# A change to a kernel

A Trainium2 kernel in raw Bass. Each change is traced through the code before it is run; then its result is given, and at the end why.

## The inputs

From the reference program:

~~~python
kernel_name = 'mk_adaln_d1_jaxref_r4_8b40f5'
~~~

The reference program's inputs, by name, type and shape:

~~~text
L0_attn_x: float32 [4, 1024, 256]
L0_attn_Wq: float32 [256, 256]
L0_attn_bq: float32 [256]
L0_attn_Wk: float32 [256, 256]
L0_attn_bk: float32 [256]
L0_attn_Wv: float32 [256, 256]
L0_attn_bv: float32 [256]
L0_ffn_gate_w: float32 [256, 8]
L0_ffn_dense_1_w: float32 [8, 1024, 256]
L0_ffn_dense_1_b: float32 [8, 1024]
L0_ffn_dense_2_w: float32 [8, 256, 512]
L0_ffn_dense_2_b: float32 [8, 256]
L0_c: float32 [4, 256]
L0_wmod: float32 [256, 1536]
~~~

## The kernel

This version passes the check below. Parts that the changes do not touch are left out, as marked.

~~~python
import math
from contextlib import ExitStack
import numpy as np
import concourse.bass as bass
from concourse import mybir
ALU = mybir.AluOpType
ACT = mybir.ActivationFunctionType
F32 = mybir.dt.float32
BF16 = mybir.dt.bfloat16
FP16 = mybir.dt.float16
I32 = mybir.dt.int32
U32 = mybir.dt.uint32
AX_X = mybir.AxisListType.X
P = 128
BATCH, SEQ, D = 4, 1024, 256
TOKENS = BATCH * SEQ
KD = D // P
EXPERTS, HID = 8, 512
KF = HID // P
TOP_K = 2
BLK = 512
NBLK = TOKENS // BLK
TPB = BLK // P
TILES = TOKENS // P
PAIRS = TOKENS * TOP_K
PCOLS = PAIRS // P
SUB = 2
MT = SUB * P
MOE_TILES = PAIRS // MT + EXPERTS - 1
SLOT_COLS = SUB * MOE_TILES
ROW = 2 * D + 4
OUT_ROWS = TOKENS + SUB * P
# ... lines 33 to 57 left out
def adaln_moe_kernel(nc, x, wqkv, bqkv, gate_w, w1, b1, w2, b2, c_t, wmod, dft, idft, ident, tri, iota, ramp, out):
    place, order = psum_plan()
    ROT = 4
    h_scratch = nc.dram_tensor("h_scratch", (TOKENS, ROW), I32).ap()
    mod_tab = nc.dram_tensor("mod_tab", (BATCH, 4, D), I32).ap()
    x_blk = x.rearrange("(t j p) d -> t p j d", p=P, j=TPB)
    out_blk = out[0:TOKENS, :].rearrange("(t j p) d -> t p j d", p=P, j=TPB)
# ... lines 65 to 67 left out
    with ExitStack() as ctx:
        def sb(name, shape, dt=F32):
            return ctx.enter_context(nc.sbuf_tensor(name, shape, dt))
        def sem(name):
            return ctx.enter_context(nc.semaphore(name))
        def sems(name, n):
            return [sem(f"{name}{i}") for i in range(n)]
        w1_sb = sb("w1_sb", [P, 2, EXPERTS * KD * 2 * HID], FP16)
        w_stage = sb("w_stage", [P, 2, WCH])
        ident_sb = sb("ident_sb", [P, P])
        ident_h = sb("ident_h", [P, P], FP16)
        ident_sw = sb("ident_sw", [P, P])
        ident_neg = sb("ident_neg", [P, P], FP16)
        gb_bc = sb("gb_bc", [P, 2, D])
        gates = sb("gates", [P, TILES, EXPERTS])
        best = sb("best", [P, TILES, 8])
        best_i = sb("best_i", [P, TILES, 8], U32)
        iota_all = sb("iota_all", [P, P + 1])
        iota_sb = iota_all[:, 0:P]
# ... lines 87 to 91 left out
        def carve(n):
            cursor[0] += n
            assert cursor[0] <= REGION, cursor
            return region[:, cursor[0] - n:cursor[0]]
# ... lines 96 to 113 left out
        h2_parts = carve(TPB * D).bitcast(FP16).rearrange("p (j a d) -> p j a d", j=TPB, a=2)
        h2_rows = h2_parts.rearrange("p j a d -> p (j a d)").bitcast(I32).rearrange("p (j d) -> p j d", j=TPB)
        mod_bc = carve(BATCH * 3 * D).rearrange("p (b m d) -> p b m d", b=BATCH, m=3)
        NF = 2 * P + 1
# ... lines 118 to 120 left out
        gate_h = carve(KD * EXPERTS).bitcast(FP16).rearrange("p (a k e) -> p a k e", a=2, k=KD)
# ... lines 122 to 149 left out
        w2_sb = carve(EXPERTS * KF * D).bitcast(FP16).rearrange("p (a n) -> p a n", a=2)
        xg_raw = carve(XG * SUB * ROW)
        xg = xg_raw.bitcast(FP16).rearrange("p (s u d) -> p s u d", s=XG, u=SUB)
        xg_rows = xg_raw.bitcast(I32).rearrange("p (s u d) -> p s u d", s=XG, u=SUB)
        xg_t = carve(2 * SUB * D).bitcast(FP16).rearrange("p (s c n) -> p s c n", s=2, c=2 * KD)
        gs = carve(SUB * HID).rearrange("p (f n) -> p f n", f=KF)
        vv = carve(2 * SUB * HID).rearrange("p (s f n) -> p s f n", s=2, f=KF)
        hid = carve(2 * SUB * HID).bitcast(FP16).rearrange("p (s a f n) -> p s a f n", s=2, a=2, f=KF)
        b1_t = carve(EXPERTS * 2 * KF).rearrange("p (e a q) -> p e a q", e=EXPERTS, a=2)
        b2_bc = carve(EXPERTS * D)
        y_sb = w_stage[:, 1, 0:2 * SUB * D].rearrange("p (s u d) -> p s u d", s=2, u=SUB)
        gather_idx = carve(SLOT_COLS).bitcast(I32)
        scatter_idx = carve(SLOT_COLS).bitcast(I32)
        te_word = carve(SIX + 1).bitcast(I32)
        second = carve(SLOT_COLS)
        pw_now = carve(2 * SUB).rearrange("p (s u) -> p s u", s=2)
        te_cmp = carve(TE * EXPERTS).rearrange("p (i e) -> p i e", e=EXPERTS)
        perm = carve(3 * SLOT_COLS).rearrange("p (a i) -> p a i", a=3)
        tile_e = carve(TE)
        words = carve(SIX + 1)
        spare = carve(SUB)
        pw_tmp = carve(2 * TILES).rearrange("p (a t) -> p a t", a=2)
        pw_row = carve(4 * TILES).rearrange("p (t a) -> p t a", a=4)
# ... lines 173 to 179 stand in the diff
        ramp_i = ramp_sb[:, 0:P * PCOLS].rearrange("p (i c) -> p i c", c=PCOLS)
        ramp_c = ramp_sb[:, P * PCOLS:]
        C1 = 2 * TPB * (NBLK - 2)
        C2 = PCOLS - C1
        picked = carve(EXPERTS * (C1 + 2) // 2).bitcast(BF16)[:, 0:EXPERTS * (C1 + 1)].rearrange("p (e c) -> p e c", e=EXPERTS)
        keep = carve(EXPERTS * (C1 + 2) // 2).bitcast(BF16)[:, 0:EXPERTS * (C1 + 1)].rearrange("p (e c) -> p e c", e=EXPERTS)
        ahead = carve(EXPERTS * (C1 + 2) // 2).bitcast(BF16)[:, 0:EXPERTS * (C1 + 1)].rearrange("p (e c) -> p e c", e=EXPERTS)
        picked2 = carve(EXPERTS * (C2 + 2) // 2).bitcast(BF16)[:, 0:EXPERTS * (C2 + 1)].rearrange("p (e c) -> p e c", e=EXPERTS)
        keep2 = carve(EXPERTS * (C2 + 2) // 2).bitcast(BF16)[:, 0:EXPERTS * (C2 + 1)].rearrange("p (e c) -> p e c", e=EXPERTS)
        ahead2 = carve(EXPERTS * (C2 + 2) // 2).bitcast(BF16)[:, 0:EXPERTS * (C2 + 1)].rearrange("p (e c) -> p e c", e=EXPERTS)
        sel = carve(PCOLS * EXPERTS).rearrange("p (c e) -> p c e", e=EXPERTS)
        pick = carve(PCOLS)
        rank = carve(PCOLS)
        rank_i = carve(2 * PCOLS).bitcast(I32).rearrange("p (a c) -> p a c", a=2)
        rank_hi = carve(PCOLS)
        lo16 = carve(PCOLS // 2).bitcast(FP16)
        hi16 = carve(PCOLS // 2).bitcast(FP16)
        offset = carve(PCOLS)
        small = carve(6 * EXPERTS).rearrange("p (a e) -> p a e", e=EXPERTS)
        pcol1 = carve(2)
        assert cursor[0] <= extra_at, (cursor, extra_at)
        ps = ctx.enter_context(nc.psum_tensor("ps", [P, 8, 512], F32))
        TP, OUT, ROT0 = 0, 2, 4
        def rot(item):
            return ps[:, ROT0 + place[item] % ROT, :]
        c_in, sca_in, wmod_in, wraw_in, bq_in, ident_in, const_in, bias_in, mod_out, mod_in = (sem(n) for n in (
            "c_in sca_in wmod_in wraw_in bq_in ident_in const_in bias_in mod_out mod_in").split())
        x_in = sems("x_in", XS)
        x2_out, h2_out = sem("x2_out"), sem("h2_out")
        (sig_done, silu_done, sca_mm, sca_copied, sca_ready, pe_setup, act_setup, mod_mm, mod_copied, mod_ready, ga_ready,
         ln1_stats, ln1_agg, ln1_var, ln1_std, ln1_rstd, n_ready, tp_done, ht_ready, z_mm, z_ready, sq_ready,
         mag_ready, root_ready, eps_ready, den_ready, all_ready, rec_ready, rkv_ready, rq_ready, uk_ready,
         prod_ready, scan_ready, uq_ready, x1_ready, g_ready, nymm, ny_read, ny_absd, ny_rec, ny_unitd, ny_kvd,
         pre_mm, tot_read, ny_sum, ny_done, row_mm, row_ready, idft_done, x2_ready, ln2_stats,
         ln2_agg, ln2_var, ln2_std, ln2_rstd, h2_mid, h2_ready, tp2_done, h2t_ready, gate_mm, gate_ready) = (
            sem(n) for n in (
                "sig_done silu_done sca_mm sca_copied sca_ready pe_setup act_setup mod_mm mod_copied mod_ready ga_ready "
                "ln1_stats ln1_agg ln1_var ln1_std ln1_rstd n_ready tp_done ht_ready z_mm z_ready sq_ready "
                "mag_ready root_ready eps_ready den_ready all_ready rec_ready rkv_ready rq_ready uk_ready "
                "prod_ready scan_ready uq_ready x1_ready g_ready nymm ny_read ny_absd ny_rec ny_unitd ny_kvd "
# ... lines 220 to 228 stand in the diff
        w_in = sems("w_in", 4)
        iota_in, gb_in = sem("iota_in"), sem("gb_in")
        w_lo = sems("w_lo", 2)
        lo_mm, w_hi, gate_split, h2_hi, h2_lo, hid_hi, y_mid = (sem(n) for n in (
            "lo_mm w_hi gate_split h2_hi h2_lo hid_hi y_mid").split())
        gathered = sems("gathered", XG)
        xgt, scattered = sems("xgt", 2), sems("scattered", 2)
        pw_set, pw_ready, gb_out, pw_out, spare_out = (sem(n) for n in (
            "pw_set pw_ready gb_out pw_out spare_out").split())
        (up_g, up_v, gs_ready, gs_clip, v_ready, h_ready, hid_ready, down_done,
         y_ready, b1_ready) = (sem(n) for n in (
            "up_g up_v gs_ready gs_clip v_ready h_ready hid_ready down_done "
            "y_ready b1_ready").split())
        block = ctx.enter_context(nc.Block())
        def bank_free(e, item):
            n = place[item] - ROT
            if n >= 0:
                kind, t, i = order[n]
                s, v = {"z": (z_ready, 6 * t + i + 1), "ny": (ny_read, t + 1), "pre": (ny_sum, 2 * t + 2),
                        "gate": (gate_ready, t + 1), "row": (row_ready, t + 1)}[kind]
# ... lines 249 to 252 left out
        LAST = NBLK - 1
# ... lines 254 to 259 left out
        def load_weights(sp, n):
            if n in (18, 19):
                sp.wait_ge(prod_ready, 2 * NBLK)
            elif n >= 20:
                sp.wait_ge(w_lo[n % 2], 2 * (n // 2 - 1))
            elif n >= 2:
                sp.wait_ge(w_lo[n % 2], 2 * (n // 2))
# ... lines 267 to 275 left out
        def _(sp):
# ... lines 277 to 291 left out
            for t in range(LAST):
# ... lines 293 to 298 left out
                if t != 2 and b < BATCH:
                    sp.wait_ge(gb_in, 16 * (b // 2 + 1))
                    gain = gb_bc[:, b % 2, :].bitcast(I32).unsqueeze(1).to_broadcast([P, SEQ // P, D])
                    sp.dma_start(hs_gb[b], gain).then_inc(gb_out, 16)
                if t == BATCH + 1:
                    sp.dma_start(out[TOKENS:OUT_ROWS, :].rearrange("(u p) d -> p u d", p=P), gb_bc[:, 0:SUB, :]).then_inc(spare_out, 16)
# ... lines 305 to 309 left out
                else:
# ... lines 311 to 313 left out
                    sp.dma_start(ramp_sb, ramp.partition_broadcast(P)).then_inc(ramp_in, 16)
# ... lines 315 to 339 left out
        def _(pe):
            def transform_weights():
                pe.wait_ge(wraw_in, 32)
                for c in range(3):
                    for kd in range(KD):
                        for ke in range(KD):
                            mm = pe.matmul(ps[:, c * KD + kd, 0:NF], wraw[:, c, ke, kd * P:(kd + 1) * P],
                                           dft_sb[:, ke, :], start=(ke == 0), stop=(ke == KD - 1))
                        mm.then_inc(pe_setup, 1)
                scale_columns()
                pe.wait_ge(bq_in, 32)
                for r in range(3):
                    for ke in range(KD):
                        lhs = dft_sb[:, ke, r * P:(r + 1) * P] if r < 2 else alt_rep
                        mm = pe.matmul(ps[:, 6, 3 * r:3 * r + 3], lhs, bq_sb[:, ke, :],
                                       start=(ke == 0), stop=(ke == KD - 1))
                mm.then_inc(pe_setup, 1)
            def scale_columns():
                pe.wait_ge(sca_in, 16)
                pe.wait_ge(silu_done, 1)
                for w in range(2):
                    for kd in range(KD):
                        for ke in range(KD):
                            at = w * D + kd * P
                            mm = pe.matmul(ps[:, 7, (w * KD + kd) * BATCH:(w * KD + kd + 1) * BATCH],
                                           wmod_sb[:, ke, at:at + P], c_silu[:, ke, :],
                                           start=(ke == 0), stop=(ke == KD - 1))
                mm.then_inc(sca_mm, 1)
            def modulation_rows():
                pe.wait_ge(wmod_in, 16)
                for half in range(2):
                    for ke in range(KD):
                        mm = pe.matmul(ps[0:BATCH, OUT + half, :], c_silu[:, ke, :],
                                       wmod_sb[:, ke, (2 + 2 * half) * D:(4 + 2 * half) * D],
                                       start=(ke == 0), stop=(ke == KD - 1))
                    mm.then_inc(mod_mm, 1)
            def transpose_rows(src, t, done):
                for k in range(KD):
                    for j in range(TPB):
                        mm = pe.transpose(ps[:, TP + k, j * P:(j + 1) * P], src[:, j, k * P:(k + 1) * P],
                                          ident_sb[:])
                    mm.then_inc(done, 1)
            def project(t):
# ... lines 383 to 389 left out
                if t >= 1:
                    pe.wait_ge(w_lo[1], 2 * t)
# ... lines 392 to 395 left out
                for i in range(6):
                    c, r = i // 2, i % 2
                    bank_free(pe, ("z", t, i))
                    for k in range(KD):
                        mm = pe.matmul(rot(("z", t, i)), w_spec[:, c, k, r * P:(r + 1) * P], h_t[:, k, :],
                                       start=(k == 0), stop=(k == KD - 1))
                    mm.then_inc(z_mm, 1)
                bank_free(pe, ("ny", t, 0))
                for j in range(TPB):
                    for k in range(KD):
                        mm = pe.matmul(rot(("ny", t, 0))[:, 3 * j:3 * j + 3], h_t[:, k, j * P:(j + 1) * P],
                                       w_spec[:, :, k, 2 * P], start=(k == 0), stop=(k == KD - 1))
                mm.then_inc(nymm, 1)
# ... lines 409 to 416 left out
            def gate_rows(t):
                pe.wait_ge(h2_lo, t + 1)
                pe.wait_ge(ht_ready, KD * min(t + 4, NBLK))
                pe.wait_ge(w_lo[1], 2 * (t + 3))
                for k in range(KD):
                    bank = ps[:, TP + k, :].bitcast(FP16)
                    for a in (HI, LO):
                        for j in range(TPB):
                            mm = pe.transpose(bank[:, a * BLK + j * P:a * BLK + (j + 1) * P],
                                              h2_parts[:, j, a, k * P:(k + 1) * P], ident_h[:])
                    mm.then_inc(tp2_done, 1)
            def gate(t):
                pe.wait_ge(h2t_ready, KD * (t + 1))
                bank_free(pe, ("gate", t, 0))
                for j in range(TPB):
                    n = 0
                    for k in range(KD):
                        cols = h_t[:, k, :].bitcast(FP16)
                        for xa, wa in SPLIT:
                            mm = pe.matmul(rot(("gate", t, 0))[:, j * EXPERTS:(j + 1) * EXPERTS],
# ... lines 437 to 439 left out
                mm.then_inc(gate_mm, 1)
            def low_weights(t):
                pe.wait_ge(gate_split, 4)
                for i in range(4):
                    n, at = 2 * t + i // 2, (i % 2) * BLK
                    pe.wait_ge(w_hi, n + 1)
                    if i >= 2:
                        pe.wait_ge(w_lo[0], 2 * t + i - 1)
                    pe.matmul(ps[:, TP + i % 2, :], ident_sw[:], staged(n)[:, at:at + BLK], start=True, stop=False)
                    pe.matmul(ps[:, TP + i % 2, :], ident_neg[:], parts_of(n)[HI][:, at:at + BLK],
                              start=False, stop=True).then_inc(lo_mm, 1)
            def nyquist_row(t):
                pe.wait_ge(ny_done, t + 1)
                bank_free(pe, ("row", t, 0))
                for j in range(TPB):
                    mm = pe.transpose(rot(("row", t, 0))[0:1, j * P:(j + 1) * P], ny_g[:, j:j + 1], ident_sb[:])
                mm.then_inc(row_mm, 1)
            def inverse(t):
# ... lines 458 to 464 left out
                for j in range(TPB):
                    cols = ps[:, OUT + j // 2, (j % 2) * D:(j % 2 + 1) * D]
                    pe.matmul(cols, ident_sb[:], x_sb[:, t % XS, j, :], start=True, stop=False)
                    for r in range(2):
                        mm = pe.matmul(cols, prod[:, 0, r, j * P:(j + 1) * P], idft_ga[:, r, :],
                                       start=False, stop=(r == 1))
                    if t == LAST and j == 1:
                        mm.then_inc(l_idft, 1)
                mm.then_inc(idft_done, 1)
# ... lines 474 to 479 left out
            def rank_late():
                pe.wait_ge(late_ready, 1)
                bank = rot(("row", LAST, 0))
                cols = bank[:, 0:EXPERTS * C2].rearrange("p (e c) -> p e c", e=EXPERTS)
                pe.matmul(cols, tri_b[:, 0, :], picked2[:, :, 1:C2 + 1], start=True, stop=False)
                pe.matmul(cols, tri_b[:, 1, :], ahead2[:, :, 0:C2], start=False, stop=True)
                pe.matmul(bank[:, EXPERTS * C2:EXPERTS * (C2 + 1)], tri_b[:, 1, :], ahead2[:, :, C2],
                          start=True, stop=True).then_inc(late_mm, 1)
            def last_rows(h):
                pe.wait_ge(l_lo, h + 1)
                for k in range(KD):
                    bank = ps[:, TP + k, :].bitcast(FP16)
                    for a in (HI, LO):
                        for j in (2 * h, 2 * h + 1):
                            mm = pe.transpose(bank[:, a * BLK + j * P:a * BLK + (j + 1) * P],
                                              h2_parts[:, j, a, k * P:(k + 1) * P], ident_h[:])
                    mm.then_inc(l_tp, 1)
            def last_gate(h):
                pe.wait_ge(l_ht, KD * (h + 1))
                bank_free(pe, ("gate", LAST, 0))
                for j in (2 * h, 2 * h + 1):
                    n = 0
                    for k in range(KD):
                        cols = h_t[:, k, :].bitcast(FP16)
                        for xa, wa in SPLIT:
                            mm = pe.matmul(rot(("gate", LAST, 0))[:, j * EXPERTS:(j + 1) * EXPERTS],
                                           cols[:, xa * BLK + j * P:xa * BLK + (j + 1) * P], gate_h[:, wa, k, :],
                                           start=(n == 0), stop=(n == 3 * KD - 1))
                            n += 1
                mm.then_inc(l_gate, 1)
            def place_pairs():
# ... lines 511 to 521 stand in the diff
                if t + 1 < NBLK:
                    project(t + 1)
                if t == -1:
                    modulation_rows()
                if t >= 2:
                    gate_rows(t - 2)
                if 0 <= t < NBLK:
                    nyquist_sums(t)
                if t >= 2:
                    gate(t - 2)
                low_weights(t + 1)
                if 0 <= t < NBLK:
                    nyquist_row(t)
                    inverse(t)
            rank_early()
            gate_rows(LAST - 1)
            gate(LAST - 1)
            for h in range(2):
                last_rows(h)
                last_gate(h)
# ... lines 542 to 547 stand in the diff
                pe.wait_ge(gathered[t], 16 * SUB)
                bank = ps[:, 3 - t, :].bitcast(FP16)
                for u in range(SUB):
                    for c in range(2 * KD):
                        mm = pe.transpose(bank[:, c * MT + u * P:c * MT + (u + 1) * P], xg[:, t, u, c * P:(c + 1) * P],
                                          ident_h[:])
                mm.then_inc(first_tp, 1)
            def up(t, s, e, rows):
                if rows is None:
                    pe.wait_ge(first_x, t + 1)
                else:
                    pe.wait_ge(xgt[s], 16 * SUB * rows)
                for half in range(2):
                    for a, freed, done in ((0, gs_ready, up_g), (1, v_ready, up_v)):
                        if not isinstance(t, int) or t >= 1:
                            pe.wait_ge(freed, 2 * t + half - 1)
                        for f in (2 * half, 2 * half + 1):
                            n = 0
                            for k in range(KD):
                                for wa in (HI, LO):
                                    w = w1_sb[:, wa, bass.ds(e * (KD * 2 * HID) + (k * 2 + a) * HID + f * P, P)]
                                    for xa in (HI, LO)[:2 - wa]:
                                        mm = pe.matmul(ps[:, GV + 2 * half + a, (f % 2) * MT:(f % 2 + 1) * MT], w,
# ... lines 571 to 573 left out
                        mm.then_inc(done, 1)
            def down(t, s, e):
# ... lines 576 to 578 left out
                for u in range(SUB):
                    n = 0
                    for k in range(KF):
                        for wa in (HI, LO):
                            w = w2_sb[:, wa, bass.ds(e * (KF * D) + k * D, D)]
                            for xa in (HI, LO)[:2 - wa]:
                                mm = pe.matmul(ps[:, YB + s, u * D:(u + 1) * D], hid[:, s, xa, k, u * P:(u + 1) * P], w,
                                               start=(n == 0), stop=(n == 3 * KF - 1))
                                n += 1
                mm.then_inc(down_done, 1)
# ... lines 589 to 602 left out
            for i in range(2):
                pe.wait_ge(w_lo[i], W_CHUNKS)
# ... lines 605 to 615 left out
        def _(act):
# ... lines 617 to 627 left out
            def weights_in():
                for n in range(6):
                    act.wait_ge(pe_setup, n + 1)
                    nc.scalar.activation(w_spec[:, n // KD, n % KD, :], ps[:, n, 0:NF], ACT.Copy).then_inc(act_setup, 1)
# ... lines 632 to 634 left out
                nc.scalar.activation(sca_t.rearrange("p w k b -> p (w k b)"), ps[:, 7, 0:4 * BATCH],
                                     ACT.Copy).then_inc(sca_copied, 1)
                act.wait_ge(pe_setup, 7)
                nc.scalar.activation(bias_f, ps[:, 6, 0:9], ACT.Copy).then_inc(act_setup, 1)
            def modulation_rows():
                for half in range(2):
                    act.wait_ge(mod_mm, half + 1)
                    nc.scalar.activation(mod_rows[:, 2 * half:2 * half + 2, :],
                                         ps[0:BATCH, OUT + half, :].rearrange("b (m d) -> b m d", m=2),
                                         ACT.Copy).then_inc(mod_copied, 1)
# ... lines 645 to 647 left out
            def spectra(t):
# ... lines 649 to 651 left out
                for k in range(KD):
# ... lines 653 to 657 left out
                    nc.scalar.activation(h_t[:, k, :], ps[:, TP + k, :], ACT.Identity,
                                         bias=sca_t[:, 0, k, b:b + 1],
                                         scale=sca_t[:, 1, k, b:b + 1]).then_inc(ht_ready, 1)
# ... lines 661 to 683 left out
            def gate_rows(t):
                for k in range(KD):
# ... lines 686 to 688 left out
                    nc.scalar.activation(h_t[:, k, :].bitcast(FP16), ps[:, TP + k, :].bitcast(FP16),
                                         ACT.Copy).then_inc(h2t_ready, 1)
            def gate(t):
                act.wait_ge(gate_mm, t + 1)
                nc.scalar.activation(gates[:, t * TPB:(t + 1) * TPB, :],
                                     rot(("gate", t, 0))[:, 0:TPB * EXPERTS].rearrange("p (j e) -> p j e", j=TPB),
                                     ACT.Copy, scale=1.0 / (SX * SW)).then_inc(gate_ready, 1)
            def residual(t):
# ... lines 697 to 699 left out
                nc.scalar.activation(x2, ps[:, OUT:OUT + 2, :].rearrange("p a (j d) -> p (a j) d", d=D),
                                     ACT.Copy).then_inc(x2_ready, 1)
            def split_rows(t):
# ... lines 703 to 708 left out
                nc.scalar.activation(h2_parts[:, :, HI, :], x2, ACT.Copy).then_inc(h2_hi, 1)
            def split_weights(n):
# ... lines 711 to 713 left out
                nc.scalar.activation(parts_of(n)[HI], staged(n), ACT.Copy, scale=SW).then_inc(w_hi, 1)
            def low_weights(t):
# ... lines 716 to 719 left out
                for i in range(4):
                    act.wait_ge(lo_mm, 4 * t + i + 1)
                    nc.scalar.activation(parts_of(2 * t + i // 2)[LO][:, (i % 2) * BLK:(i % 2 + 1) * BLK],
                                         ps[:, TP + i % 2, :], ACT.Copy).then_inc(w_lo[i // 2], 1)
            def last_residual(h):
                act.wait_ge(l_idft if h == 0 else idft_done, 1 if h == 0 else NBLK)
                act.wait_ge(nymm, NBLK)
                nc.scalar.activation(x_last[:, 2 * h:2 * h + 2, :],
                                     ps[:, OUT + h, :].rearrange("p (j d) -> p j d", d=D), ACT.Copy).then_inc(l_x2, 1)
            def last_std(h):
                act.wait_ge(l_var, h + 1)
                nc.scalar.activation(rstd[:, 2, 2 * h:2 * h + 2], rstd[:, 2, 2 * h:2 * h + 2], ACT.Sqrt).then_inc(l_std, 1)
            def last_split(h):
                act.wait_ge(l_h2, 2 * h + 2)
                act.wait_ge(h2_out, 16 * LAST)
                act.wait_ge(tp2_done, KD * LAST)
                nc.scalar.activation(h2_parts[:, 2 * h:2 * h + 2, HI, :], x2[:, 2 * h:2 * h + 2, :],
                                     ACT.Copy).then_inc(l_hi, 1)
            def last_rows(h):
                for k in range(KD):
                    act.wait_ge(l_tp, KD * h + k + 1)
                    both = [v.bitcast(FP16).rearrange("p (a n) -> p a n", a=2)[:, :, h * 2 * P:(h + 1) * 2 * P]
                            for v in (h_t[:, k, :], ps[:, TP + k, :])]
                    nc.scalar.activation(both[0], both[1], ACT.Copy).then_inc(l_ht, 1)
            def last_gate(h):
                act.wait_ge(l_gate, h + 1)
                at = LAST * TPB + 2 * h
# ... lines 747 to 756 stand in the diff
                                     ACT.Copy).then_inc(first_x, 1)
            def nyquist_row(t):
                act.wait_ge(row_mm, t + 1)
                act.wait_ge(g_ready, 2 * (t + 1))
                nc.scalar.activation(prod[0:1, 0, IM, :], rot(("row", t, 0))[0:1, :], ACT.Copy).then_inc(row_ready, 1)
            weights_in()
            project(1)
            spectra(0)
            for t in range(-1, NBLK):
                if t + 1 < NBLK:
                    evacuate(t + 1)
                if t == LAST:
                    residual(t - 1)
                if t >= 2:
                    gate_rows(t - 2)
                if t == -1:
                    split_weights(0)
                    split_weights(1)
                    modulation_rows()
# ... lines 776 to 785 left out
                    roots(t + 1)
                if t + 2 < NBLK:
                    spectra(t + 2)
                if 1 <= t <= NBLK:
                    split_rows(t - 1)
                split_weights(2 * t + 4)
                split_weights(2 * t + 5)
            last_residual(0)
            last_std(0)
            last_residual(1)
            last_std(1)
            gate_rows(LAST - 1)
            gate(LAST - 1)
            for h in range(2):
                last_split(h)
            for n in (20, 21):
                split_weights(n)
            for h in range(2):
                last_rows(h)
                last_gate(h)
# ... lines 806 to 813 stand in the diff
                split_weights(n)
            def gate_half(t, e):
                for half in range(2):
                    act.wait_ge(up_g, 2 * t + half + 1)
                    if half == 0 and (not isinstance(t, int) or t >= 1):
                        act.wait_ge(h_ready, t)
                    for f in range(2):
                        ins = nc.scalar.activation(gs[:, 2 * half + f, :], ps[:, 4 + 2 * half, f * MT:(f + 1) * MT],
                                                   ACT.Gelu_apprx_sigmoid, scale=1.0 / SUP,
                                                   bias=b1_t[:, bass.ds(e, 1), 0, 2 * half + f])
                    ins.then_inc(gs_ready, 1)
            def high(t, s):
                act.wait_ge(h_ready, t + 1)
                if not isinstance(t, int) or t >= 2:
                    act.wait_ge(down_done, t - 1)
                nc.scalar.activation(hid[:, s, HI], vv[:, s], ACT.Copy, scale=SH / SUP).then_inc(hid_hi, 1)
            def experts(n):
                word = act.value_load(te_word[0:1, bass.ds(n, 1)], min_val=0, max_val=8 ** (XG + 1) - 1)
                return [word >> (3 * m) & 7 for m in range(XG + 1)]
            def six_turns(n):
# ... lines 834 to 855 left out
        def _(dve):
# ... lines 857 to 876 left out
            def modulation():
                dve.wait_ge(mod_copied, 2)
                g = mod_rows[:, 0::3, :]
                V.tensor_scalar(mod_tmp, g, 0.0, 2.0, ALU.is_ge, ALU.mult).then_inc(mod_ready, 1)
# ... lines 881 to 910 left out
            def nyquist_units(t):
                dve.wait_ge(nymm, t + 1)
                V.tensor_tensor(ny, rot(("ny", t, 0))[:, 0:3 * TPB].rearrange("p (j c) -> p j c", j=TPB),
                                bias_f[:, 6:9].unsqueeze(1).to_broadcast([P, TPB, 3]), ALU.add).then_inc(ny_read, 1)
# ... lines 915 to 941 left out
            def bind(t):
# ... lines 943 to 959 left out
                V.tensor_tensor(z[:, s, QRY], z[:, s, QRY], mag[:, s, QRY, :].unsqueeze(1).to_broadcast([P, 2, BLK]),
                                ALU.mult).then_inc(uq_ready, 1)
                V.tensor_tensor(uk, z[:, s, KEY], mag[:, s, KEY, :].unsqueeze(1).to_broadcast([P, 2, BLK]),
# ... lines 963 to 966 left out
                for a in range(2):
                    V.tensor_tensor(prod[:, a], z[:, s, VAL], uk[:, a, :].unsqueeze(1).to_broadcast([P, 2, BLK]),
# ... lines 969 to 1031 left out
            def done(*group):
                for ins in group:
                    ins.then_inc(route, 1)
                steps[0] += len(group)
                dve.wait_ge(route, steps[0])
            def experts_of(pairs, hot):
                return (pick[:, pairs].unsqueeze(1).to_broadcast([P, EXPERTS, hot]),
                        iota_sb[:, 0:EXPERTS].unsqueeze(2).to_broadcast([P, EXPERTS, hot]))
            def picks(first, last, hot, mask, count):
                tiles = slice(first // 2, last // 2)
                done(V.tensor_copy(pick[:, first:last].rearrange("p (t k) -> p t k", k=TOP_K),
                                   best_i[:, tiles, 0:TOP_K]), V.memset(mask, 1.0))
                done(V.tensor_tensor(hot[:, :, 1:last - first + 1], *experts_of(slice(first, last), last - first),
# ... lines 1045 to 1050 left out
            def own_rank(first, last):
                return V.tensor_reduce(rank[:, first:last], sel[:, first:last, :], AX_X, ALU.add)
# ... lines 1053 to 1059 left out
            def rank_place(first, last):
                return V.scalar_tensor_tensor(out=lo16[:, first:last], in0=rank_hi[:, first:last], scalar=-float(P),
                                              in1=rank[:, first:last], op0=ALU.mult, op1=ALU.add)
            def low_hot(first, last):
                n = last - first
                V.tensor_tensor(lo_hot[:, :, first:last], ramp_i[:, :, first:last],
                                lo16[:, first:last].unsqueeze(1).to_broadcast([P, P, n]), ALU.is_equal
                                ).then_inc(lo_made, 1)
            def early_picks():
                dve.wait_ge(iota_in, 16)
                dve.wait_ge(top_idx, NBLK - 2)
                done(V.memset(picked[:, :, 0:1], 0.0), V.tensor_scalar(pcol1[:, 0:1], pcol, 1.0, None, ALU.add))
                picks(0, C1, picked, keep, ahead).then_inc(early_ready, 1)
            def early_ranks():
                dve.wait_ge(early_ready, 1)
                done(V.tensor_copy(picked2[:, :, 0], ahead[:, :, C1]))
                dve.wait_ge(early_mm, 1)
                cols = rot(("gate", LAST - 2, 0))[:, 0:EXPERTS * C1].rearrange("p (e c) -> p e c", e=EXPERTS)
                done(own_counts(0, C1, cols, picked))
                done(own_rank(0, C1))
                done(whole_rank(0, C1))
                done(rank_row(0, C1))
                done(rank_row_f(0, C1))
# ... lines 1083 to 1088 stand in the diff
                V.reciprocal(rstd[:, 2, :], rstd[:, 2, :]).then_inc(ln2_rstd, 1)
                dve.wait_ge(x2_out, 16 * (t + 1))
                for j in range(TPB):
                    V.scalar_tensor_tensor(out=x2[:, j, :], in0=x2[:, j, :], scalar=mv[:, 1, j, 0:1],
                                           in1=mod_bc[:, b, 2, :], op0=ALU.subtract, op1=ALU.mult).then_inc(h2_mid, 1)
                dve.wait_ge(ln2_rstd, t + 1)
                for j in range(TPB):
                    dve.wait_ge(h2_mid, TPB * t + j + 1)
                    V.scalar_tensor_tensor(out=x2[:, j, :], in0=x2[:, j, :], scalar=rstd[:, 2, j:j + 1],
                                           in1=mod_bc[:, b, 1, :], op0=ALU.mult, op1=ALU.add).then_inc(h2_ready, 1)
            ln1_moments(0)
            ln1_rows(0)
            scale_columns()
            ln1_moments(1)
            gate_parts()
            for t in range(-1, NBLK):
                if 0 <= t < NBLK:
                    nyquist_units(t)
                    bind(t)
                if t >= 1:
# ... lines 1109 to 1142 left out
            picks(C1, PCOLS, picked2, keep2, ahead2).then_inc(late_ready, 1)
            done(V.memset(pw_row, 0.0))
            dve.wait_ge(w_exp, 1)
            done(V.tensor_scalar(pw_tmp[:, 0, :], pw_tmp[:, 1, :], 1.0, None, ALU.add))
            done(V.reciprocal(pw_row[:, :, 0], pw_tmp[:, 0, :]))
            done(V.tensor_tensor(pw_tmp[:, 1, :], pw_row[:, :, 0], pw_tmp[:, 1, :], ALU.mult))
            V.tensor_tensor(pw_row[:, :, 1], pw_tmp[:, 1, :], pw_row[:, :, 0], ALU.subtract).then_inc(pw_ready, 1)
            dve.wait_ge(late_mm, 1)
            bank = rot(("row", LAST, 0))
            cols = bank[:, 0:EXPERTS * C2].rearrange("p (e c) -> p e c", e=EXPERTS)
            count, tiles, in_use, upto, begin = (small[:, i, :] for i in range(5))
            done(own_counts(C1, PCOLS, cols, picked2),
                 V.tensor_scalar(count.bitcast(I32), bank[:, EXPERTS * C2:EXPERTS * (C2 + 1)], float(MT - 1), None,
                                 ALU.add))
            done(own_rank(C1, PCOLS),
                 V.tensor_scalar(tiles.bitcast(I32), count.bitcast(I32), 8, None, ALU.logical_shift_right))
            done(whole_rank(C1, PCOLS), V.tensor_copy(in_use, tiles.bitcast(I32)))
            done(rank_row(C1, PCOLS), V.tensor_tensor_scan(upto, in_use, in_use, 0.0, ALU.add, ALU.bypass))
            done(rank_row_f(C1, PCOLS), V.tensor_tensor(begin, upto, in_use, ALU.subtract))
            done(rank_place(C1, PCOLS), V.tensor_scalar(begin, begin, float(SUB), None, ALU.mult))
            for first, last, hot in ((0, C1, picked), (C1, PCOLS, picked2)):
                n = last - first
                done(V.tensor_tensor(sel[:, first:last, :].rearrange("p c e -> p e c"), hot[:, :, 1:n + 1],
                                     begin.unsqueeze(2).to_broadcast([P, EXPERTS, n]), ALU.mult))
            done(V.tensor_reduce(offset, sel, AX_X, ALU.add))
            done(V.tensor_tensor(hi16, rank_hi, offset, ALU.add))
            low_hot(C1, PCOLS)
# ... lines 1170 to 1183 stand in the diff
            done(V.tensor_scalar(tile_e, tile_e, float(EXPERTS - 1), None, ALU.min))
            sixes = tile_e.rearrange("p (n m) -> p n m", m=XG)
            done(V.tensor_copy(words, sixes[:, 0:SIX + 1, 0]))
            for m in range(1, XG):
                done(V.scalar_tensor_tensor(out=words, in0=sixes[:, 0:SIX + 1, m], scalar=float(8 ** m), in1=words,
                                            op0=ALU.mult, op1=ALU.add))
            V.scalar_tensor_tensor(out=te_word, in0=sixes[:, 1:SIX + 2, 0], scalar=float(8 ** XG), in1=words,
                                   op0=ALU.mult, op1=ALU.add).then_inc(tiles_ready, 1)
# ... lines 1192 to 1201 stand in the diff
                                   ALU.is_equal, ALU.mult) for u in range(SUB)])
            V.scalar_tensor_tensor(out=scatter_idx, in0=perm[:, 1, :], scalar=-1.0, in1=perm[:, 2, :],
                                   op0=ALU.add, op1=ALU.add).then_inc(tiles_ready, 1)
            dve.wait_ge(tiles_ready, 3)
            dve.wait_ge(bias_in, 16 * 2)
            V.tensor_scalar(b1_t[:, :, 1, :], b1_t[:, :, 1, :], 1.0, SUP, ALU.add, ALU.mult).then_inc(b1_ready, 1)
            dve.wait_ge(b1_ready, 1)
            for n in (22, 23):
                dve.wait_ge(w_hi, n + 1)
                hi, lo = parts_of(n)
                V.scalar_tensor_tensor(out=lo, in0=staged(n), scalar=SW, in1=hi,
                                       op0=ALU.mult, op1=ALU.subtract).then_inc(w_lo[n % 2], 2)
            flat = xg_raw.rearrange("p (s u d) -> p s u d", s=XG, u=SUB)
            gains, weights = flat[:, :, :, D:2 * D], flat[:, :, :, 2 * D:2 * D + 2]
            def hidden(t, s, e):
                for half in range(2):
                    dve.wait_ge(up_v, 2 * t + half + 1)
                    for f in range(2):
                        ins = V.tensor_scalar(vv[:, s, 2 * half + f, :], ps[:, 5 + 2 * half, f * MT:(f + 1) * MT],
                                              b1_t[:, bass.ds(e, 1), 1, 2 * half + f], (LIMIT + 1.0) * SUP,
# ... lines 1222 to 1233 left out
            def rows_out(t, s, q, e, free):
                for u in range(SUB):
                    V.tensor_scalar(pw_now[:, s, u:u + 1], weights[:, q, u, 1:2], second[:, bass.ds(SUB * t + u, 1)],
# ... lines 1237 to 1240 left out
                for u in range(SUB):
                    V.scalar_tensor_tensor(out=y_sb[:, s, u, :], in0=ps[:, 2 + s, u * D:(u + 1) * D],
# ... lines 1243 to 1273 left out
        def _(pool):
# ... lines 1275 to 1298 left out
            def gather(t, u):
                at = SUB * t + u
                if t >= XG:
                    if t - XG < 2:
                        pool.wait_ge(first_tp, t - XG + 1)
# ... lines 1304 to 1326 left out
                    gather(t, u)
            for t in range(MOE_TILES):
                for u in range(SUB):
                    scatter(t, u)
                if t + XG < MOE_TILES:
                    for u in range(SUB):
                        gather(t + XG, u)
def constants():
    f32 = np.float32
    e, k = np.arange(D), np.arange(P)
    turn = 2.0 * np.pi * ((e[:, None] * k[None, :]) % D) / D
    alt = np.where(e % 2 == 0, 1.0, -1.0)
    dft = np.concatenate([np.cos(turn), -np.sin(turn), alt[:, None]], axis=1).astype(f32)
    inv_re = np.cos(turn).T * np.where(k == 0, 1.0, 2.0)[:, None] / D
    inv_im = -np.sin(turn).T * 2.0 / D
    inv_im[0] = alt / D
    idft = np.stack([inv_re, inv_im], axis=1).astype(f32)
    i = np.arange(P)
    tri = np.zeros((P, 4, P), f32)
    tri[:, 0] = i[:, None] <= i[None, :]
# ... lines 1347 to 1353 stand in the diff
def kernel(L0_attn_x, L0_attn_Wq, L0_attn_bq, L0_attn_Wk, L0_attn_bk, L0_attn_Wv, L0_attn_bv, L0_ffn_gate_w,
           L0_ffn_dense_1_w, L0_ffn_dense_1_b, L0_ffn_dense_2_w, L0_ffn_dense_2_b, L0_c, L0_wmod):
    import concourse.bacc as bacc
    from concourse.bass_utils import run_bass_kernel_spmd
    def rows(a):
        a = np.asarray(a)
        return a.reshape(-1, P, a.shape[-1]).transpose(1, 0, 2)
    w1 = np.asarray(L0_ffn_dense_1_w).reshape(EXPERTS, HID, 2, KD, P)
    w2 = np.asarray(L0_ffn_dense_2_w).reshape(EXPERTS, D, KF, P)
    arrays = {
        "x": np.asarray(L0_attn_x).reshape(TOKENS, D),
        "wqkv": np.stack([rows(w) for w in (L0_attn_Wk, L0_attn_Wv, L0_attn_Wq)], axis=1),
        "bqkv": np.stack([np.asarray(b).reshape(KD, P).T for b in (L0_attn_bk, L0_attn_bv, L0_attn_bq)], axis=2),
        "gate_w": rows(L0_ffn_gate_w),
        "w1": w1.transpose(4, 0, 3, 2, 1).reshape(P, -1),
        "b1": np.asarray(L0_ffn_dense_1_b).reshape(EXPERTS, KF, P, 2).transpose(2, 0, 3, 1).reshape(P, -1),
        "w2": w2.transpose(3, 0, 2, 1).reshape(P, -1),
        "b2": np.asarray(L0_ffn_dense_2_b).reshape(-1),
        "c_t": rows(np.asarray(L0_c).T),
        "wmod": rows(L0_wmod),
# ... lines 1374 to 1377 left out
    for name, a in arrays.items():
        a = np.ascontiguousarray(a)
# ... lines 1380 to 1384 left out
    return r.results[0]["out_rows"][0:TOKENS].reshape(BATCH, SEQ, D)
~~~

## The check

Each version is built for the chip and then run in the instruction-level simulator with its race detector on. The run must end, and the outputs must be finite and agree with the reference within bounds. A version can fail by a data race, a semaphore race, a deadlock, NaN or inf, wrong values, a read of memory that it has not written, or a refusal by the build. The simulator fills memory that was never written with NaN and refuses most reads of bytes that still belong to an earlier tile. The race detector takes semaphore waits and drains, with what follows from them, as order. Queue order serves between TensorE's matmuls and transposes, except in the row-tile case below; on another engine it does not order a compute instruction's write after an earlier compute instruction's read, whatever the distance. It also counts as data races, when nothing orders them, two engines on one PSUM bank and 32-partition quadrant, reads included; two matmuls from different row tiles of one tiling mode into one bank and quadrant; and two Pool instructions in which different Q7 cores both read or both write the same 16 partitions, the cores being counted from each operand's start partition. A wait on an engine's compute instruction covers its earlier compute instructions. Most reads of SBUF or PSUM bytes last written under another tensor's name are refused, padding included.

## Change 1, to the kernel above

~~~diff
--- before.py
+++ after.py
@@ -173,7 +173,13 @@
         assert cursor[0] <= extra_at + 2 * WCH + 8 * BLK
         cursor[0] = extra_at + 2 * WCH + 8 * BLK
         hi_hot = carve(SLOT_COLS * PCOLS // 2).bitcast(FP16).rearrange("p (i c) -> p i c", c=PCOLS)
-        hi_val = carve(SLOT_COLS * PCOLS).bitcast(FP16).rearrange("p (a i c) -> p a i c", a=2, c=PCOLS)
+        hi_val = carve(SLOT_COLS * PCOLS // 2).bitcast(FP16).rearrange("p (i c) -> p i c", c=PCOLS)
+        PARTS = 4
+        PC = PCOLS // PARTS
+        in_part = carve(PCOLS // 2).bitcast(FP16)
+        part_at = carve(PARTS)
+        placed = carve(PARTS * SLOT_COLS).rearrange("p (q i) -> p q i", q=PARTS)
+        placed_k = carve(PARTS * SLOT_COLS).rearrange("p (q i) -> p q i", q=PARTS)
         cursor[0] = EXPERTS * KF * D
         lo_hot = carve(P * PCOLS // 2).bitcast(FP16).rearrange("p (i c) -> p i c", c=PCOLS)
         ramp_sb = carve((P + 1) * PCOLS // 2).bitcast(FP16)
@@ -220,9 +226,9 @@
                 "pre_mm tot_read ny_sum ny_done row_mm row_ready idft_done x2_ready ln2_stats "
                 "ln2_agg ln2_var ln2_std ln2_rstd h2_mid h2_ready tp2_done h2t_ready gate_mm gate_ready").split())
         (route, w_exp, perm_mm, tiles_ready, w_sub, top_max, top_idx, ramp_in, early_ready, early_mm, late_ready,
-         late_mm, lo_made, hi_made, row_made, col_made, first_tp, first_x) = (
+         late_mm, lo_made, hi_made, row_made, first_tp, first_x) = (
             sem(n) for n in ("route w_exp perm_mm tiles_ready w_sub top_max top_idx ramp_in early_ready early_mm "
-                             "late_ready late_mm lo_made hi_made row_made col_made first_tp first_x").split())
+                             "late_ready late_mm lo_made hi_made row_made first_tp first_x").split())
         (l_idft, l_x2, l_stats, l_agg, l_var, l_std, l_rstd, l_mid, l_h2, l_hi, l_lo, l_tp, l_ht, l_gate, l_gates) = (
             sem(n) for n in ("l_idft l_x2 l_stats l_agg l_var l_std l_rstd l_mid l_h2 l_hi l_lo l_tp l_ht "
                              "l_gate l_gates").split())
@@ -511,11 +517,11 @@
                 pe.wait_ge(l_x2, 2)
                 pe.wait_ge(lo_made, 2)
                 for c in range(PCOLS):
-                    if c % C2 == 0:
-                        pe.wait_ge(row_made, c // C2 + 1)
-                        pe.wait_ge(col_made, c // C2 + 1)
-                    mm = pe.matmul(ps[:, OUT, 0:2 * SLOT_COLS].rearrange("p (a i) -> p a i", a=2), lo_hot[:, :, c],
-                                   hi_val[:, :, :, c], start=(c == 0), stop=(c == PCOLS - 1))
+                    q = c // PC
+                    if c % PC == 0:
+                        pe.wait_ge(row_made, q + 1)
+                    mm = pe.matmul(ps[:, OUT, q * SLOT_COLS:(q + 1) * SLOT_COLS], lo_hot[:, :, c], hi_val[:, :, c],
+                                   start=(c % PC == 0), stop=(c % PC == PC - 1))
                 mm.then_inc(perm_mm, 1)
             transform_weights()
             for t in range(-1, NBLK):
@@ -542,6 +548,7 @@
             rank_late()
             low_weights(9)
             place_pairs()
+            pe.wait_ge(w_lo[1], 2 * 10)
             low_weights(10)
             YB, GV = 2, 4
             def first_rows(t):
@@ -747,10 +754,6 @@
                 cols = rot(("gate", LAST, 0))[:, 2 * h * EXPERTS:(2 * h + 2) * EXPERTS]
                 nc.scalar.activation(gates[:, at:at + 2, :], cols.rearrange("p (j e) -> p j e", j=2),
                                      ACT.Copy, scale=1.0 / (SX * SW)).then_inc(l_gates, 1)
-            def column_part(q):
-                act.wait_ge(hi_made, q + 1)
-                nc.scalar.activation(hi_val[:, 0, :, q * C2:(q + 1) * C2], hi_hot[:, :, q * C2:(q + 1) * C2],
-                                     ACT.Copy, scale=pcol1[:, 0:1]).then_inc(col_made, 1)
             def first_rows(t):
                 act.wait_ge(first_tp, t + 1)
                 nc.scalar.activation(xg_t[:, t].rearrange("p c n -> p (c n)"), ps[:, 3 - t, :].bitcast(FP16),
@@ -806,8 +809,6 @@
             act.wait_ge(w_sub, 1)
             nc.scalar.activation(pw_tmp[:, 1, :], pw_tmp[:, 0, :], ACT.Exp).then_inc(w_exp, 1)
             low_weights(9)
-            for q in range(PCOLS // C2):
-                column_part(q)
             nc.scalar.activation(pcol1[:, 1:2], pcol1[:, 0:1], ACT.Gelu_apprx_sigmoid)
             low_weights(10)
             for n in (22, 23):
@@ -1083,6 +1084,8 @@
                 done(rank_place(0, C1))
                 dve.wait_ge(ramp_in, 16)
                 low_hot(0, C1)
+                done(V.tensor_scalar(in_part, ramp_c, pcol1[:, 0:1], None, ALU.add),
+                     V.tensor_scalar(part_at, iota_sb[:, 0:PARTS], float(P * PC // TOP_K), None, ALU.mult))
             def ln2_rows(t):
                 b = t // 2
                 dve.wait_ge(ln2_std, t + 1)
@@ -1170,14 +1173,14 @@
             dve.wait_ge(h2_out, 16 * NBLK)
             dve.wait_ge(x2_out, 16 * NBLK)
             dve.wait_ge(idft_done, NBLK)
-            for q in range(PCOLS // C2):
-                part = slice(q * C2, (q + 1) * C2)
-                wide = [P, SLOT_COLS, C2]
+            for q in range(PARTS):
+                part = slice(q * PC, (q + 1) * PC)
+                wide = [P, SLOT_COLS, PC]
                 V.tensor_tensor(hi_hot[:, :, part], ramp_i[:, 0:SLOT_COLS, part],
                                 hi16[:, part].unsqueeze(1).to_broadcast(wide), ALU.is_equal).then_inc(hi_made, 1)
                 dve.wait_ge(hi_made, q + 1)
-                V.tensor_tensor(hi_val[:, 1, :, part], hi_hot[:, :, part],
-                                ramp_c[:, part].unsqueeze(1).to_broadcast(wide), ALU.mult).then_inc(row_made, 1)
+                V.tensor_tensor(hi_val[:, :, part], hi_hot[:, :, part],
+                                in_part[:, part].unsqueeze(1).to_broadcast(wide), ALU.mult).then_inc(row_made, 1)
             done(V.tensor_tensor(te_cmp, iota_sb[:, 0:TE].unsqueeze(2).to_broadcast([P, TE, EXPERTS]),
                                  upto.unsqueeze(1).to_broadcast([P, TE, EXPERTS]), ALU.is_ge))
             done(V.tensor_reduce(tile_e, te_cmp, AX_X, ALU.add))
@@ -1192,10 +1195,15 @@
             done(*[V.tensor_scalar(spare[:, u:u + 1], pcol, float(TOKENS + u * P + 1), None, ALU.add)
                    for u in range(SUB)])
             dve.wait_ge(perm_mm, 1)
-            done(V.tensor_copy(perm[:, 1, :], ps[:, OUT, 0:SLOT_COLS]))
-            done(V.tensor_tensor(perm[:, 0, :], perm[:, 1, :], ps[:, OUT, SLOT_COLS:2 * SLOT_COLS], ALU.add))
-            done(V.tensor_scalar(second, perm[:, 0, :], float(TOKENS + 1), None, ALU.is_ge))
-            done(V.scalar_tensor_tensor(out=perm[:, 1, :], in0=second, scalar=-float(TOKENS), in1=perm[:, 0, :],
+            spots = ps[:, OUT, 0:PARTS * SLOT_COLS].rearrange("p (q i) -> p q i", q=PARTS)
+            done(V.scalar_tensor_tensor(out=placed, in0=spots, scalar=1.0,
+                                        in1=part_at.unsqueeze(2).to_broadcast([P, PARTS, SLOT_COLS]),
+                                        op0=ALU.is_ge, op1=ALU.mult),
+                 V.tensor_scalar(placed_k, spots, float(P * PC // TOP_K + 1), None, ALU.is_ge))
+            done(V.tensor_tensor(placed, placed, spots, ALU.add),
+                 V.tensor_reduce(second, placed_k.rearrange("p q i -> p i q"), AX_X, ALU.add))
+            done(V.tensor_reduce(perm[:, 0, :], placed.rearrange("p q i -> p i q"), AX_X, ALU.add))
+            done(V.scalar_tensor_tensor(out=perm[:, 1, :], in0=second, scalar=-float(P * PC // TOP_K), in1=perm[:, 0, :],
                                         op0=ALU.mult, op1=ALU.add))
             V.tensor_scalar(gather_idx, perm[:, 1, :], -1.0, 0.0, ALU.add, ALU.max).then_inc(tiles_ready, 1)
             done(*[V.tensor_scalar(perm[:, 2, u::SUB], perm[:, 1, u::SUB], 0.0, spare[:, u:u + 1],
@@ -1347,7 +1355,7 @@
     tri[:, 1] = 1.0
     tri[:, 3] = alt[:P, None]
     c = np.arange(PCOLS)
-    ramp = np.concatenate([np.repeat(i, PCOLS), P * (c // TOP_K + c % TOP_K * TILES)]).astype(np.float16)
+    ramp = np.concatenate([np.repeat(i, PCOLS), P * (c % 16 // TOP_K) + P * 8 * (c % TOP_K)]).astype(np.float16)
     iota = np.concatenate([np.broadcast_to(i, (P, P)), i[:, None]], axis=1).astype(f32)
     return {"dft": dft.reshape(KD, P, -1).transpose(1, 0, 2), "idft": idft, "ident": np.eye(P, dtype=f32),
             "tri": tri, "iota": iota, "ramp": ramp}
~~~

### Trace

**Step 1. The diff in order.**
- Hunk 1: `hi_val` halves to `[P, 78, 64]` FP16. `PARTS = 4` and `PC = 16` appear. `in_part`, `part_at`, `placed` and `placed_k` are carved behind it.
- Hunk 2: semaphore `col_made` goes.
- Hunk 3: `place_pairs` makes four accumulation groups of 78 columns in bank OUT (2), each group now waiting on `row_made` only.
- Hunk 4: PE gains `pe.wait_ge(w_lo[1], 2 * 10)` before `low_weights(10)`.
- Hunks 5 and 6: ACT's `column_part` and its four calls go.
- Hunk 7: `early_ranks` writes `in_part` and `part_at`.
- Hunk 8: the DVE loop multiplies `hi_hot` by `in_part`.
- Hunk 9: decoding of the bank through `placed`, `placed_k`, `second` and `perm`.
- Hunk 10: host constant `ramp`.

**Step 2. Sizes.** PCOLS = 8192/128 = 64, MOE_TILES = 32+7 = 39, SLOT_COLS = 78, C1 = 48, C2 = 16. `hi_val` falls from 4992 words to 2496. The additions are 32+4+312+312 = 660 words. The span from `hi_hot` on falls from 7488 words to 5652, so no space problem arises. Bank OUT holds 4*78 = 312 fp32 columns of 512.

**Step 3. Values.** Does FP16 hold them? `ramp_c` peaks at 128*7 + 1024 = 1920. `pcol1[:, 0:1]` is `pcol` + 1, at most 128, so `in_part` is at most 2048, and FP16 is exact on integers to 2048. The lowest value is 1. At c = 0, p = 0 it is 1. At c = 37 (q = 2, k = 1, tile 18), c%16//2 = 2, so it is 256+1024+p+1. At c = 63 it is 896+1024+p+1.

Decode for c = 37: spot ≥ 1, so `part_at` = 2*1024 is added, giving 2048+256+1024+p+1 in `perm[:, 0]`. `placed_k` tests ≥ 1025: 1281+p passes, so `second` = 1. Subtracting 1024 leaves 2304+p+1 = 128*18+p+1, the token plus one. For k = 0 the greatest spot is 896+128 = 1024, which fails the test, as it should. A slot with no pair gives zero throughout, and then `gather_idx` = max(-1, 0) = 0 and the spare row is chosen, as with the old code. Each slot gets at most one pair, so at least three of the four groups contribute 0 and the sums are exact.

**Step 4. Accumulation groups.** Does the `start` at c = 16 damage group 0? The Trainium skill's page on PSUM says that the first matmul clears the written-bits of the bank in its quadrants, and not the data. Group 0 finished at c = 15, and no later matmul of `place_pairs` touches columns 0..77. Groups run one after another on disjoint columns, so all four results stay. `mm.then_inc(perm_mm, 1)` sits on c = 63, and matmuls complete in program order.

**Step 5. `row_made`.** PE waits 1, 2, 3, 4 at c = 0, 16, 32, 48. DVE increments once for each q after `hi_val[:, :, part]`. Each multiply follows `dve.wait_ge(hi_made, q + 1)`. While PE reads part q, DVE writes other columns of `hi_val`, thus other bytes. `lo_hot` stays covered by `pe.wait_ge(lo_made, 2)`.

**Step 6. Waits lost with `column_part`.** PE's wait on `col_made` used to prove that ACT had finished `low_weights(9)`, whose last reads are banks TP and TP+1. `low_weights(10)` writes TP at i = 0 with only `w_hi` and `gate_split` waits. The new line replaces the lost order: `w_lo[1]` gets 2 per t, and t = 0..9 gives 20, reached by ACT's last copy of t = 9. Could DVE's `then_inc(w_lo[n % 2], 2)` for n = 23 reach it early? It needs `w_hi` 24, from `split_weights(23)`, which ACT issues after `low_weights(10)`, whose `lo_mm` comes after this PE wait. Only ACT's increments can meet it.

ACT also lost the order after DVE's `h2_out`, `x2_out` and `idft_done` waits. `split_weights(22)` writes `w2_sb`, which shares the region with first-phase buffers. It follows `low_weights(10)`, which waits on `lo_mm` 41 to 44. PE issues those after `place_pairs`, and that waits on `row_made` 4, so the chain is restored.

**Step 7. The ACT Gelu on `pcol1`.** It reads column 0, written in `early_picks`, and writes column 1. Earlier the `hi_made` wait ordered it. Now ACT has `act.wait_ge(w_sub, 1)` and `lo_mm` for t = 9. PE issues the latter after `rank_late`, which waited on `late_ready`, incremented by DVE's late `picks`. `early_ready` belongs to the same in-order DVE stream and PE's `rank_early` precedes it. The read is ordered after the write. DVE reads only column 0 of `pcol1`, so no DVE read of `pcol1` meets column 1.

**Step 8. Deadlock.** DVE reaches the `hi_hot` loop without anything from ACT beyond what it needed before. PE needs `row_made`, then `w_lo[1]` from ACT's `low_weights(9)`, which needs PE's earlier `lo_mm`. ACT then waits for PE's `low_weights(10)`. No cycle shows.

**Step 9. Early `in_part` write.** `ramp_in` is waited just above it. `pcol1` column 0 and `iota_in` were settled in `early_picks`. Both new writes go through `done`, so later reads are ordered. The `part_at` operand is fp32, and the scalar pointer is `[P, 1]`; both are legal.

Which first-phase bytes lie there? `in_part` and `part_at` start 4992 words past the start of `hi_hot`, inside the old `hi_val`, which was written only after `h2_out`, `x2_out` and `idft_done` reached their ends. `early_ranks` runs before DVE's waits for the last block's stores. `early_mm` comes from `rank_early`, issued after `inverse(LAST)`, so every `idft_done` matmul is behind it and PE operands such as `prod` are free. If these 36 words lay in `x2`, `h2_parts` or `mod_bc`, the write would harm the last block if it still needed them then. The carves that would tell (lines 96 to 113, 118 to 149) are left out, so this stays an unproved risk.

**Step 10. Decoding on DVE.** Each instruction takes one PSUM input, `spots`, the other being SBUF. The first group writes `placed` and `placed_k`, which are independent. The second updates `placed` in place on identical patterns and reduces `placed_k` into `second`. The third reduces `placed`. Each `done` waits in between. PSUM reads precede `gather_idx`, and PE's `first_rows(1)` reuses bank 2 only after `gathered[1]`, which follows `tiles_ready`. No bank conflict arises.

**Step 11. Weighing.** No printed line yields a fault. Arithmetic, group order and the replaced waits hold. The riskiest access is `in_part` written in `early_ranks`. `dve.wait_ge(early_mm, 1)` closes it for PE operands, while aliasing with last-block buffers cannot be read off. The forecast is a pass, with a data race from that alias as the main alternative.

Verdict before the run: it passes the check (chance of passing: 77 in 100).

### Result

The version passed the check. It also gave the right result on a Trainium2 chip.

## Why change 1 passed

A near version failed with a data race:

~~~text
PsumBankConflict: PSUM bank conflict (core 0): PE WRITE(ps) and the earlier Activation READ(ps) both use PSUM bank 0, partitions 0-31, and nothing orders them: the earlier instruction is Activation instruction #248 and engine PE is only synchronized with Activation instructions through #247.
Prior Instruction I-7018 : ACT Activation wait:S[lo_mm]>=39 out=[dt.float16@region_set+13312:[[65680, 128], [1, 512]]] in=[dt.float32@ps_set:[[4096, 128], [1, 512]], 0, 1, 0] func=ActivationFunctionType.Copy  update:S[w_lo1]++1
[cut]
~~~

From that version to this one:

~~~diff
--- before.py
+++ after.py
@@ -549,4 +549,5 @@
             low_weights(9)
             place_pairs()
+            pe.wait_ge(w_lo[1], 2 * 10)
             low_weights(10)
             YB, GV = 2, 4
~~~

The change could most easily break where PE writes PSUM banks 0 and 1 again. Waiting on `col_made` in `place_pairs` had also shown that ACT was through `low_weights(9)`, because `column_part` stood behind it on ACT. With that wait gone, `pe.wait_ge(w_lo[1], 2 * 10)` restores the order.

The near version lacks only this line. Its message names ACT #248, waiting on `lo_mm` >= 39 and incrementing `w_lo1`. Since 39 = 4*9 + 2 + 1, this is the copy of t = 9, i = 2, which reads bank 0. PE's wait there that reached furthest into ACT's stream was at i = 3, `pe.wait_ge(w_lo[0], 2 * t + i - 1)`, value 20, reached by the copy for i = 1: #247. The PE write is likely the i = 0 matmul of `low_weights(10)`, for which the printed code has no wait on #248.

`w_lo[1]` rises by 2 per t, so 20 covers the reads of both banks for t = 9. DVE's increment of 2 for n = 23 cannot meet the wait early, as it needs `w_hi` 24, which ACT gives after `low_weights(10)`.

The rule comes from the message, and the Trainium skill's PSUM page agrees: two engines on one bank and quadrant need an order, reads included.

The trace in hindsight. Step 6 decided it: it found the order lost with `col_made` and counted `w_lo[1]` to 20.

Step 10 has one false phrase, "Each instruction takes one PSUM input": three of the printed decoding instructions read `spots`, while both reductions and the `perm[:, 1, :]` instruction read none. At most one is what holds.

Step 9 left aliasing of `in_part` and `part_at` open, since the carves are not printed; the simulator pass settles it for this check, and the chip run gave the right result. Its account of `early_mm` rests on the left-out body of `rank_early`. Step 10's claim that the gathers follow `tiles_ready`, and Step 8's claim on what DVE needs from ACT, also rest partly on left-out lines.

To carry over. When a semaphore wait is removed together with the work it guarded, list the earlier instructions of that engine which it also covered, and check that the next write to a PSUM bank they read still waits for the last of those reads.
